# A change to a kernel

A Trainium2 kernel in raw Bass for eight cores. Each change is traced through the code before it is run; then its result is given, and at the end why.

## The inputs

The reference program's inputs, by name, type and shape, before any split over the cores:

~~~text
x: float32 [2, 2048, 512]
ctx_768: float32 [2, 77, 384]
L0_xattn_norm_g: float32 [512]
L0_xattn_norm_b: float32 [512]
L0_xattn_tnorm_g: float32 [384]
L0_xattn_tnorm_b: float32 [384]
L0_xattn_Wq: float32 [512, 512]
L0_xattn_bq: float32 [512]
L0_xattn_Wk: float32 [384, 512]
L0_xattn_bk: float32 [512]
L0_xattn_Wv: float32 [384, 512]
L0_xattn_bv: float32 [512]
L0_ffn_U1: float32 [512, 128]
L0_ffn_V1: float32 [128, 2048]
L0_ffn_b1: float32 [2048]
L0_ffn_U2: float32 [2048, 128]
L0_ffn_V2: float32 [128, 512]
L0_ffn_b2: float32 [512]
~~~

## The kernel

This version passes the check below.

~~~python
from contextlib import ExitStack
import numpy as np
import concourse.bass as bass
from concourse import mybir
ALU = mybir.AluOpType
ACT = mybir.ActivationFunctionType
AX = mybir.AxisListType
F32 = mybir.dt.float32
F32R = mybir.dt.float32r
P = 128
CORES = 8
EPS = 1e-5
HEADS = 16
DMA = 16
VECS = (("ng", 4), ("nb", 4), ("tg", 3), ("tb", 3), ("bq", 4), ("bk", 4), ("b1", 16))
def xattn_ffn(nc, x, ctx, vecs, rows, Wq, Wk, Wv, U1, V1, U2, V2, out):
    TB, D = x.shape
    N, L = ctx.shape
    F = V1.shape[1]
    RANK = V2.shape[0]
    HD = D // HEADS
    DC, LC, FC, TT = D // P, L // P, F // P, TB // P
    J = P // HD
    G = HEADS // J
    TH = TB // 2
    FP = FC // 2
    SCALE = float(HD) ** -0.5
    RING = 3
    HOLD = 3
    assert TB == 512 and D == 512 and RANK == P and J == 4 and DC == G
    with ExitStack() as stack:
        def sb(name, shape, dt=F32):
            return stack.enter_context(nc.sbuf_tensor(name, shape, dt))
        def sem(name):
            return stack.enter_context(nc.semaphore(name))
        xs = sb("xs", [P, TT, D])
        xn = sb("xn", [P, TT, D])
        x1 = sb("x1", [P, TT, D])
        xt = sb("xt", [P, DC, TB])
        wq = sb("wq", [P, G, DC * P])
        xth = sb("xth", [P, DC, TH], F32R)
        xtl = sb("xtl", [P, DC, TH], F32R)
        wqs = sb("wqs", [P, 2, G, DC * P], F32R)
        wk = sb("wk", [P, LC, D])
        wv = sb("wv", [P, LC, D])
        u1 = sb("u1", [P, DC, RANK])
        u1_chunks = sb("u1_chunks", [P, RANK])
        v1 = sb("v1", [P, F])
        u2 = sb("u2", [P, FC, RANK])
        v2 = sb("v2", [P, D])
        qh = sb("qh", [P, G, TB], F32R)
        ql = sb("ql", [P, G, TB], F32R)
        kf = sb("kf", [P, G, N])
        kbd = sb("kbd", [P, G, J * N], F32R)
        kh = sb("kh", [P, G, N], F32R)
        kl = sb("kl", [P, G, N], F32R)
        c_raw = sb("c_raw", [N, L])
        c_nrm = sb("c_nrm", [N, L])
        c_t = sb("c_t", [P, LC, N])
        vs = sb("vs", [N, D])
        ones = sb("ones", [N, G, HD])
        w = sb("w", [N, 2, HEADS, TH])
        yt = sb("yt", [P, 2, G, TH])
        mid = sb("mid", [P, 2, TB], F32R)
        mid2 = sb("mid2", [P, 2, TB], F32R)
        v2s = sb("v2s", [P, 2, D], F32R)
        v1s = sb("v1s", [P, 2, F], F32R)
        row_v = sb("row_v", [N, D])
        row_o = sb("row_o", [P, D])
        vec = sb("vec", [P, sum(n for _, n in VECS)])
        ident = sb("ident", [P, P])
        select_raw = sb("select_raw", [P, G])
        mhalf = sb("mhalf", [P, 2])
        inv_d = sb("inv_d", [P, 1])
        bks = sb("bks", [P, G])
        table = sb("table", [P, 1])
        mneg = sb("mneg", [P, TT, P])
        mneg_t = sb("mneg_t", [P, TB], F32R)
        select = sb("select", [P, G, N], F32R)
        rinv = sb("rinv", [P, TT, HEADS])
        cst = sb("cst", [N, 6]); cmv = sb("cmv", [N, 2]); cvar = sb("cvar", [N, 1]); crs = sb("crs", [N, 1])
        st1 = sb("st1", [P, TT, 6]); mv1 = sb("mv1", [P, TT, 2]); var1 = sb("var1", [P, TT]); rs1 = sb("rs1", [P, TT])
        st2 = sb("st2", [P, TT, 6]); mv2 = sb("mv2", [P, TT, 2]); var2 = sb("var2", [P, TT]); rs2 = sb("rs2", [P, TT])
        y = xn
        u2s = wqs[:].rearrange("p s g (f r) -> p s (g f) r", r=RANK)
        hs = (qh, ql)
        x1b = xn
        x1t = xt
        sums = wk[:, 0, :].rearrange("p (a t) -> p a t", a=2)
        p_sb, mid_f = wk[:, 1, :], wk[:, 2, :]
        h = wv[:, 0:2, :]
        xo = xs
        col, at = {}, 0
        for name, n in VECS:
            col[name] = vec[:, at:at + n]
            at += n
        quad = stack.enter_context(nc.psum_tensor("quad", [P, J, 512], F32))
        high = [stack.enter_context(nc.psum_tensor(f"bank{i}", [P, 512], F32))[:] for i in range(J, 8)]
        bank = [quad[:, i, :] for i in range(J)] + high
        ctx_bank, key_bank, val_bank, mean_bank = bank[5], bank[4], bank[6], bank[5]
        turn_bank = [bank[0:2], bank[4:6]]
        q_bank = [[bank[6], bank[7], bank[6], bank[7]], [bank[7], bank[6], bank[7], bank[6]]]
        max_bank = [bank[0:4], [bank[4], bank[5], bank[4], bank[5]]]
        turned_max = [bank[0], bank[7]]
        y_bank = [[bank[4], bank[5]], [bank[5], bank[0]]]
        sum_bank = [bank[6], bank[6]]
        yb_bank = [[bank[7], bank[4]], [bank[3], bank[0]]]
        back_bank = [[bank[1], bank[2]], [bank[5], bank[3]]]
        p_bank = [bank[7], bank[0]]
        rsb_bank = [bank[1], bank[5]]
        h_bank = [bank[4], bank[7], bank[1]]
        u2_bank = [bank[2], bank[6]]
        out_bank = [bank[3], bank[0], bank[5], bank[2]]
        ctx_in = sem("ctx_in"); vec_in = sem("vec_in"); rowv_in = sem("rowv_in"); rowo_in = sem("rowo_in")
        x_in = [sem(f"x_in{t}") for t in range(TT)]
        wq_in = [sem(f"wq_in{g}") for g in range(G)]
        wk_in = [sem(f"wk_in{c}") for c in range(LC)]
        wv_in = sem("wv_in"); u1_in = sem("u1_in"); v1_in = sem("v1_in"); u2_in = sem("u2_in"); v2_in = sem("v2_in")
        out_done = sem("out_done")
        consts = sem("consts"); ident_done = sem("ident_done"); zeroed = sem("zeroed"); ones_done = sem("ones_done")
        select_sum = sem("select_sum"); select_done = sem("select_done")
        ctx_step = sem("ctx_step"); ctx_rstd = sem("ctx_rstd"); ctx_norm = sem("ctx_norm")
        ct_full = sem("ct_full"); ct_done = sem("ct_done")
        st1_done = sem("st1_done"); mv1_done = sem("mv1_done"); ln1_var = sem("ln1_var"); ln1_rstd = sem("ln1_rstd")
        norm_done = sem("norm_done"); xt_full = sem("xt_full"); xt_act = sem("xt_act"); xt_dve = sem("xt_dve")
        xth_done = sem("xth_done"); xtl_done = sem("xtl_done"); wq_hi = sem("wq_hi"); wq_lo = sem("wq_lo")
        k_full = sem("k_full"); bks_done = sem("bks_done"); kf_done = sem("kf_done")
        kh_done = sem("kh_done"); kbd_dve = sem("kbd_dve"); kbd_act = sem("kbd_act"); kl_done = sem("kl_done")
        v_full = sem("v_full"); v_done = sem("v_done")
        u1_sum = sem("u1_sum"); mean_full = sem("mean_full"); u1_done = sem("u1_done")
        q_full = sem("q_full"); q_hi = sem("q_hi"); q_lo = sem("q_lo")
        max_full = sem("max_full"); max_done = sem("max_done"); mt_full = sem("mt_full"); mt_done = sem("mt_done")
        sc_full = sem("sc_full"); exp_done = sem("exp_done")
        y_full = sem("y_full"); sum_full = sem("sum_full"); yt_done = sem("yt_done"); sums_done = sem("sums_done")
        sb_full = sem("sb_full"); yb_full = sem("yb_full"); rinv_done = sem("rinv_done"); div_done = sem("div_done")
        x1_done = sem("x1_done"); st2_done = sem("st2_done"); mv2_done = sem("mv2_done")
        ln2_var = sem("ln2_var"); ln2_rstd = sem("ln2_rstd"); rsb_full = sem("rsb_full")
        back_full = sem("back_full"); x1t_done = sem("x1t_done")
        p_full = sem("p_full"); p_copy = sem("p_copy"); mid_f_done = sem("mid_f_done"); mid_hi = sem("mid_hi")
        mid_done = sem("mid_done")
        v1_hi = sem("v1_hi"); v1_lo = sem("v1_lo"); u2_hi = sem("u2_hi"); u2_lo = sem("u2_lo")
        h_full = sem("h_full"); gelu_done = sem("gelu_done"); h_hi_act = sem("h_hi_act"); h_hi_dve = sem("h_hi_dve")
        h_lo = sem("h_lo"); h_used = sem("h_used")
        mid2_hi = sem("mid2_hi"); mid2_done = sem("mid2_done"); v2_hi = sem("v2_hi"); v2_lo = sem("v2_lo"); x1b_done = sem("x1b_done"); out_full = sem("out_full"); out_sum = sem("out_sum")
        def half_cols(half):
            return slice(TH * half, TH * (half + 1))
        def tile_cols(t):
            return slice(P * t, P * (t + 1))
        block = stack.enter_context(nc.Block())
        @block.sync
        def _(sp):
            sp.dma_start(c_raw[:], ctx).then_inc(ctx_in, DMA)
            for t in range(2):
                sp.dma_start(xs[:, t, :], x[P * t:P * (t + 1), :]).then_inc(x_in[t], DMA)
            sp.dma_start(vec[:], vecs).then_inc(vec_in, DMA)
            for c in range(LC):
                sp.dma_start(wk[:, c, :], Wk[:, c, :]).then_inc(wk_in[c], DMA)
            for g in range(G):
                sp.dma_start(wq[:, g, :], Wq[g]).then_inc(wq_in[g], DMA)
            for t in range(2, TT):
                sp.dma_start(xs[:, t, :], x[P * t:P * (t + 1), :]).then_inc(x_in[t], DMA)
            sp.dma_start(wv[:], Wv).then_inc(wv_in, DMA)
            sp.dma_start(row_v[:], rows[:, 0:D].to_broadcast([N, D])).then_inc(rowv_in, DMA)
            sp.dma_start(u1[:], U1).then_inc(u1_in, DMA)
            sp.dma_start(v1[:], V1).then_inc(v1_in, DMA)
            sp.dma_start(u2[:], U2).then_inc(u2_in, DMA)
            sp.dma_start(v2[:], V2).then_inc(v2_in, DMA)
            sp.dma_start(row_o[:], rows[:, D:2 * D].to_broadcast([P, D])).then_inc(rowo_in, DMA)
            for t in range(TT):
                sp.wait_ge(out_sum, t + 1)
                sp.dma_start(out[P * t:P * (t + 1), :], xo[:, t, :]).then_inc(out_done, DMA)
            sp.wait_ge(out_done, DMA * TT)
        @block.tensor
        def _(pe):
            def warm_up(n):
                pe.wait_ge(ident_done, 1)
                for _ in range(n):
                    pe.matmul(bank[7][:, 0:P], ident[:], ident[:], start=True, stop=True)
            def turn_context():
                pe.wait_ge(ctx_norm, 1)
                for c in range(LC):
                    mm = pe.transpose(ctx_bank[:, N * c:N * (c + 1)], c_nrm[:, P * c:P * (c + 1)], ident[0:N, 0:N])
                mm.then_inc(ct_full, 1)
            def turn(t):
                half, i = divmod(t, 2)
                pe.wait_ge(norm_done, t + 1)
                if t == 2:
                    pe.wait_ge(ct_done, LC)
                    pe.wait_ge(kf_done, 1)
                for c in range(DC):
                    o = turn_bank[half][c // 2]
                    at = TH * (c % 2) + P * i
                    mm = pe.transpose(o[:, at:at + P], xn[:, t, P * c:P * (c + 1)], ident[:])
                    if c % 2 == 1:
                        mm.then_inc(xt_full, 1)
            def keys(c):
                pe.wait_ge(wk_in[c], DMA)
                pe.wait_ge(ct_done, c + 1)
                for g in range(G):
                    mm = pe.matmul(key_bank[:, N * g:N * (g + 1)], wk[:, c, P * g:P * (g + 1)], c_t[:, c, :],
                                   start=(c == 0 and g == 0), stop=(c == LC - 1 and g == G - 1))
                if c == LC - 1:
                    mm.then_inc(k_full, 1)
            def values(c):
                if c == 0:
                    pe.wait_ge(wv_in, DMA)
                    pe.wait_ge(q_lo, G - 1)
                mm = pe.matmul(val_bank[0:N, :], c_t[:, c, :], wv[:, c, :], start=(c == 0), stop=(c == LC - 1))
                if c == LC - 1:
                    mm.then_inc(v_full, 1)
            def mean_u1():
                pe.wait_ge(u1_sum, 1)
                pe.wait_ge(xth_done, DC)
                pe.wait_ge(xt_dve, 4)
                pe.matmul(mean_bank[:, 0:RANK], inv_d[:].to_broadcast([P, P]), u1_chunks[:], start=True,
                          stop=True).then_inc(mean_full, 1)
            def project_q(half, g):
                o = q_bank[half][g]
                n = G * half + g
                if half == 0:
                    pe.wait_ge(wq_in[g], DMA)
                if half == 1 and g == 1:
                    pe.wait_ge(v_done, 1)
                if n >= 2:
                    pe.wait_ge(q_lo, G if n == G else n - 1)
                if half == 0:
                    for i, c in enumerate((0, 2, 1, 3)):
                        if g == 0:
                            pe.wait_ge(xt_dve if c >= 2 else xt_act, i // 2 + 1)
                        mm = pe.matmul(o[:, 0:TH], wq[:, g, P * c:P * (c + 1)], xt[:, c, 0:TH],
                                       start=(i == 0), stop=(i == DC - 1))
                else:
                    pe.wait_ge(wq_hi, g + 1)
                    for c in range(DC):
                        if g == 0:
                            pe.wait_ge(xth_done, c + 1)
                        pe.matmul(o[:, 0:TH], wqs[:, 0, g, P * c:P * (c + 1)], xth[:, c, :], start=(c == 0), stop=False)
                    pe.wait_ge(wq_lo, g + 1)
                    for c in range(DC):
                        pe.matmul(o[:, 0:TH], wqs[:, 1, g, P * c:P * (c + 1)], xth[:, c, :], start=False, stop=False)
                    if g == 0:
                        pe.wait_ge(xtl_done, 1)
                    for c in range(DC):
                        mm = pe.matmul(o[:, 0:TH], wqs[:, 0, g, P * c:P * (c + 1)], xtl[:, c, :], start=False,
                                       stop=(c == DC - 1))
                mm.then_inc(q_full, 1)
            def max_pass(half, g, k):
                t, s = 2 * half + k, 2 * g + k
                pe.wait_ge(q_hi, G * half + g + 1)
                if half == 0 and s == 0:
                    pe.wait_ge(kbd_dve, 2)
                    pe.wait_ge(kbd_act, 2)
                if half == 1 and s == 0:
                    pe.wait_ge(u1_done, 1)
                deep = 4 if half == 0 else 2
                if s >= deep:
                    pe.wait_ge(max_done, 2 * G * half + s + 1 - deep)
                pe.matmul(max_bank[half][s % 4][:, 0:J * N], qh[:, g, tile_cols(t)], kbd[:, g, :],
                          start=True, stop=True).then_inc(max_full, 1)
            def turn_max(half):
                pe.wait_ge(max_done, 2 * G * (half + 1))
                if half == 1:
                    pe.wait_ge(q_lo, 2 * G)
                for k in range(2):
                    mm = pe.transpose(turned_max[half][:, P * k:P * (k + 1)], mneg[:, 2 * half + k, :], ident[:])
                mm.then_inc(mt_full, 1)
            def scores(half, pair):
                if half or pair:
                    pe.wait_ge(exp_done, G * half + 2 * pair)
                if pair == 0:
                    pe.wait_ge(mt_done, half + 1)
                    pe.wait_ge(q_lo, G * half + G)
                if half == 0 and pair == 0:
                    pe.wait_ge(select_done, 1)
                    pe.wait_ge(kl_done, 1)
                tokens = half_cols(half)
                for i in range(2):
                    g = 2 * pair + i
                    at = slice(TH * i, TH * (i + 1))
                    for j in range(J):
                        r = slice(HD * j, HD * (j + 1))
                        pe.matmul(quad[0:N, j, at], kbd[r, g, N * j:N * (j + 1)], qh[r, g, tokens], start=True, stop=False)
                    for j in range(J):
                        r = slice(HD * j, HD * (j + 1))
                        pe.matmul(quad[0:N, j, at], kl[r, g, :], qh[r, g, tokens], start=False, stop=False)
                    for j in range(J):
                        r = slice(HD * j, HD * (j + 1))
                        pe.matmul(quad[0:N, j, at], kbd[r, g, N * j:N * (j + 1)], ql[r, g, tokens], start=False, stop=False)
                    for j in range(J):
                        r = slice(HD * j, HD * (j + 1))
                        mm = pe.matmul(quad[0:N, j, at], select[r, g, :], mneg_t[r, tokens], start=False, stop=True)
                mm.then_inc(sc_full, 1)
            def weights_values(half, g):
                pe.wait_ge(exp_done, G * half + (g + 1 if half == 0 or g < 2 else G))
                if half == 0 and g == 0:
                    pe.wait_ge(v_done, 1)
                    pe.wait_ge(ones_done, G)
                    pe.wait_ge(max_done, 4 * G)
                    pe.wait_ge(q_lo, 2 * G)
                if half == 1 and g == 0:
                    pe.wait_ge(rinv_done, 2)
                at = slice(TH * (g % 2), TH * (g % 2 + 1))
                for j in range(J):
                    hd = J * g + j
                    mm = pe.matmul(y_bank[half][g // 2][HD * j:HD * (j + 1), at], vs[:, HD * hd:HD * (hd + 1)],
                                   w[:, half, hd, :], start=True, stop=True)
                if g % 2:
                    mm.then_inc(y_full, 1)
                for j in range(J):
                    hd = J * g + j
                    mm = pe.matmul(sum_bank[half][HD * j:HD * (j + 1), 0:TH], ones[:, g, :], w[:, half, hd, :],
                                   start=(g == 0), stop=(g == G - 1))
                if g == G - 1:
                    mm.then_inc(sum_full, 1)
            def turn_y(half):
                pe.wait_ge(sums_done, half + 1)
                for k in range(2):
                    mm = pe.transpose(sum_bank[half][:, P * k:P * (k + 1)], sums[:, half, P * k:P * (k + 1)], ident[:])
                mm.then_inc(sb_full, 1)
                pe.wait_ge(yt_done, 2 * half + 2)
                if half == 0:
                    pe.wait_ge(mt_done, 2)
                for k in range(2):
                    for g in range(G):
                        mm = pe.transpose(yb_bank[half][k][:, P * g:P * (g + 1)], yt[:, half, g, P * k:P * (k + 1)],
                                          ident[:])
                    mm.then_inc(yb_full, 1)
            def turn_back(t):
                half, k = divmod(t, 2)
                if half == 0:
                    pe.wait_ge(exp_done, 2 * G)
                pe.wait_ge(x1_done, t + 1)
                for c in range(DC):
                    mm = pe.transpose(back_bank[half][k][:, P * c:P * (c + 1)], x1[:, t, P * c:P * (c + 1)], ident[:])
                mm.then_inc(back_full, 1)
            def down1(half):
                pe.wait_ge(x1t_done, 2 * half + 2)
                if half == 0:
                    pe.wait_ge(u1_done, 1)
                for c in range(DC):
                    mm = pe.matmul(p_bank[half][:, 0:TH], u1[:, c, :], x1t[:, c, half_cols(half)],
                                   start=(c == 0), stop=(c == DC - 1))
                mm.then_inc(p_full, 1)
            def spread_rstd(half):
                pe.wait_ge(ln2_rstd, half + 1)
                for k in range(2):
                    t = 2 * half + k
                    mm = pe.matmul(rsb_bank[half][:, P * k:P * (k + 1)], rs2[:, t:t + 1].to_broadcast([P, P]), ident[:],
                                   start=True, stop=True)
                mm.then_inc(rsb_full, 1)
            def hidden(half, pair):
                n = FP * half + pair
                if pair == 0:
                    pe.wait_ge(mid_hi, half + 1)
                if n == 0:
                    pe.wait_ge(v1_lo, 4)
                if n >= RING:
                    pe.wait_ge(gelu_done, 2 * (n + 1 - RING))
                for i in range(2):
                    cols = slice(P * (2 * pair + i), P * (2 * pair + i + 1))
                    o = h_bank[n % RING][:, TH * i:TH * (i + 1)]
                    pe.matmul(o, v1s[:, 0, cols], mid[:, 0, half_cols(half)], start=True, stop=False)
                    pe.matmul(o, v1s[:, 1, cols], mid[:, 0, half_cols(half)], start=False, stop=False)
                    if pair == 0:
                        pe.wait_ge(mid_done, half + 1)
                    mm = pe.matmul(o, v1s[:, 0, cols], mid[:, 1, half_cols(half)], start=False, stop=True)
                mm.then_inc(h_full, 1)
            def down2_hi(half, pair):
                n = FP * half + pair
                if half == 0:
                    pe.wait_ge(h_hi_act, pair + 1)
                else:
                    pe.wait_ge(h_hi_dve, pair + 1)
                if n == 0:
                    pe.wait_ge(u2_lo, 4)
                o = u2_bank[half][:, 0:TH]
                for i in range(2):
                    f = 2 * pair + i
                    for part in range(2):
                        pe.matmul(o, u2s[:, part, f, :], hs[0][:, n % HOLD, TH * i:TH * (i + 1)],
                                  start=(f == 0 and part == 0), stop=False)
            def down2_lo(half, pair):
                n = FP * half + pair
                o = u2_bank[half][:, 0:TH]
                pe.wait_ge(h_lo, n + 1)
                for i in range(2):
                    f = 2 * pair + i
                    mm = pe.matmul(o, u2s[:, 0, f, :], hs[1][:, n % HOLD, TH * i:TH * (i + 1)],
                                   start=False, stop=(f == FC - 1))
                mm.then_inc(h_used, 1)
            def up2(t):
                pe.wait_ge(mid2_hi, t + 1)
                if t == 0:
                    pe.wait_ge(v2_lo, 1)
                    pe.wait_ge(mid_done, 2)
                pe.matmul(out_bank[t][:], mid2[:, 0, tile_cols(t)], v2s[:, 0, :], start=True, stop=False)
                pe.matmul(out_bank[t][:], mid2[:, 0, tile_cols(t)], v2s[:, 1, :], start=False, stop=False)
                pe.wait_ge(mid2_done, t + 1)
                pe.matmul(out_bank[t][:], mid2[:, 1, tile_cols(t)], v2s[:, 0, :], start=False, stop=True).then_inc(out_full, 1)
            warm_up(10)
            warm_up(1)
            turn_context()
            warm_up(1)
            warm_up(1)
            warm_up(1)
            warm_up(1)
            warm_up(1)
            keys(0)
            warm_up(1)
            keys(1)
            turn(0)
            turn(1)
            keys(2)
            project_q(0, 0)
            warm_up(1)
            project_q(0, 1)
            max_pass(0, 0, 0)
            project_q(0, 2)
            max_pass(0, 0, 1)
            turn(2)
            max_pass(0, 1, 0)
            max_pass(0, 1, 1)
            max_pass(0, 2, 0)
            turn(3)
            values(0)
            project_q(0, 3)
            max_pass(0, 2, 1)
            values(1)
            values(2)
            max_pass(0, 3, 0)
            mean_u1()
            max_pass(0, 3, 1)
            project_q(1, 0)
            project_q(1, 1)
            max_pass(1, 0, 0)
            turn_max(0)
            max_pass(1, 0, 1)
            project_q(1, 2)
            max_pass(1, 1, 0)
            scores(0, 0)
            max_pass(1, 1, 1)
            max_pass(1, 2, 0)
            project_q(1, 3)
            max_pass(1, 2, 1)
            max_pass(1, 3, 0)
            max_pass(1, 3, 1)
            scores(0, 1)
            turn_max(1)
            weights_values(0, 0)
            weights_values(0, 1)
            scores(1, 0)
            weights_values(0, 2)
            weights_values(0, 3)
            scores(1, 1)
            turn_y(0)
            weights_values(1, 0)
            weights_values(1, 1)
            turn_back(0)
            turn_back(1)
            weights_values(1, 2)
            weights_values(1, 3)
            down1(0)
            spread_rstd(0)
            turn_y(1)
            hidden(0, 0)
            hidden(0, 1)
            hidden(0, 2)
            turn_back(2)
            hidden(0, 3)
            turn_back(3)
            hidden(0, 4)
            down2_hi(0, 0)
            down2_lo(0, 0)
            down2_hi(0, 1)
            hidden(0, 5)
            down2_lo(0, 1)
            down2_hi(0, 2)
            down2_lo(0, 2)
            down2_hi(0, 3)
            hidden(0, 6)
            down2_lo(0, 3)
            hidden(0, 7)
            down1(1)
            spread_rstd(1)
            down2_hi(0, 4)
            down2_lo(0, 4)
            down2_hi(0, 5)
            down2_lo(0, 5)
            down2_hi(0, 6)
            hidden(1, 0)
            hidden(1, 1)
            down2_lo(0, 6)
            hidden(1, 2)
            down2_hi(0, 7)
            hidden(1, 3)
            hidden(1, 4)
            down2_hi(1, 0)
            down2_lo(0, 7)
            down2_lo(1, 0)
            hidden(1, 5)
            down2_hi(1, 1)
            down2_lo(1, 1)
            hidden(1, 6)
            down2_hi(1, 2)
            down2_lo(1, 2)
            down2_hi(1, 3)
            down2_lo(1, 3)
            hidden(1, 7)
            up2(0)
            down2_hi(1, 4)
            down2_lo(1, 4)
            down2_hi(1, 5)
            down2_lo(1, 5)
            down2_hi(1, 6)
            down2_lo(1, 6)
            down2_hi(1, 7)
            down2_lo(1, 7)
            up2(1)
            up2(2)
            up2(3)
        @block.scalar
        def _(act):
            def exp_table():
                act.wait_ge(consts, 1)
                act.activation(table[:], mhalf[:, 0:1], ACT.Exp)
            def gelu_table():
                act.activation(table[:], mhalf[:, 0:1], ACT.Gelu_apprx_tanh)
            def context():
                act.wait_ge(vec_in, DMA)
                act.wait_ge(ct_full, 1)
                for c in range(LC):
                    act.activation(c_t[:, c, :], ctx_bank[:, N * c:N * (c + 1)], ACT.Identity, bias=col["tb"][:, c:c + 1],
                                   scale=col["tg"][:, c:c + 1]).then_inc(ct_done, 1)
            def key_block(j):
                act.wait_ge(kh_done, 1)
                act.wait_ge(zeroed, 1)
                act.activation(kbd[HD * j:HD * (j + 1), :, N * j:N * (j + 1)], kh[HD * j:HD * (j + 1), :, :],
                               ACT.Copy).then_inc(kbd_act, 1)
            def turned():
                act.wait_ge(xt_full, 3)
                for c in range(2):
                    act.activation(xt[:, c, half_cols(0)], turn_bank[0][0][:, TH * c:TH * (c + 1)], ACT.Identity,
                                   bias=col["nb"][:, c:c + 1], scale=col["ng"][:, c:c + 1]).then_inc(xt_act, 1)
            def turned_hi(c):
                if c < 2:
                    act.wait_ge(xt_full, 7)
                else:
                    act.wait_ge(xt_dve, 4)
                act.activation(xth[:, c, :], turn_bank[1][c // 2][:, TH * (c % 2):TH * (c % 2 + 1)], ACT.Identity,
                               bias=col["nb"][:, c:c + 1], scale=col["ng"][:, c:c + 1]).then_inc(xth_done, 1)
            def query_weight_hi(g):
                act.wait_ge(wq_in[g], DMA)
                act.activation(wqs[:, 0, g, :], wq[:, g, :], ACT.Copy).then_inc(wq_hi, 1)
            def query(half, g):
                act.wait_ge(q_full, G * half + g + 1)
                act.activation(qh[:, g, half_cols(half)], q_bank[half][g][:, 0:TH], ACT.Identity,
                               bias=col["bq"][:, g:g + 1]).then_inc(q_hi, 1)
            def exponent(half, g):
                act.wait_ge(sc_full, 2 * half + g // 2 + 1)
                act.activation(w[:, half, J * g:J * (g + 1), :], quad[0:N, :, TH * (g % 2):TH * (g % 2 + 1)],
                               ACT.Exp).then_inc(exp_done, 1)
            def lift(half, i):
                act.wait_ge(y_full, 2 * half + i + 1)
                act.activation(yt[:, half, 2 * i:2 * i + 2, :], y_bank[half][i][:].rearrange("p (g t) -> p g t", g=2),
                               ACT.Copy).then_inc(yt_done, 1)
            def turned_back(t):
                half, k = divmod(t, 2)
                act.wait_ge(back_full, t + 1)
                act.activation(x1t[:, :, tile_cols(t)], back_bank[half][k][:].rearrange("p (c t) -> p c t", c=DC),
                               ACT.Copy).then_inc(x1t_done, 1)
            def copy_p(half):
                act.wait_ge(p_full, half + 1)
                act.activation(p_sb[:, half_cols(half)], p_bank[half][:, 0:TH], ACT.Copy).then_inc(p_copy, 1)
            def weight_hi(part):
                cols = slice(D * part, D * (part + 1))
                act.wait_ge(v1_in, DMA)
                act.activation(v1s[:, 0, cols], v1[:, cols], ACT.Copy).then_inc(v1_hi, 1)
            def weight3_hi():
                act.wait_ge(v2_in, DMA)
                act.activation(v2s[:, 0, :], v2[:], ACT.Copy).then_inc(v2_hi, 1)
            def weight2_hi(part):
                four = slice(4 * part, 4 * (part + 1))
                act.wait_ge(u2_in, DMA)
                act.wait_ge(q_full, G + part + 1)
                act.activation(u2s[:, 0, four, :], u2[:, four, :], ACT.Copy).then_inc(u2_hi, 1)
            def gelu(half, pair):
                n = FP * half + pair
                act.wait_ge(h_full, n + 1)
                if n >= 2:
                    act.wait_ge(h_lo, n - 1)
                for i in range(2):
                    f = 2 * pair + i
                    act.activation(h[:, n % 2, TH * i:TH * (i + 1)], h_bank[n % RING][:, TH * i:TH * (i + 1)],
                                   ACT.Gelu_apprx_tanh, bias=col["b1"][:, f:f + 1]).then_inc(gelu_done, 1)
            def round_h(pair):
                act.wait_ge(gelu_done, 2 * pair + 2)
                if pair >= HOLD:
                    act.wait_ge(h_used, pair + 1 - HOLD)
                act.activation(hs[0][:, pair % HOLD, :], h[:, pair % 2, :], ACT.Copy).then_inc(h_hi_act, 1)
            exp_table()
            context()
            query_weight_hi(0)
            turned()
            key_block(2)
            query(0, 0)
            key_block(3)
            query_weight_hi(1)
            query_weight_hi(2)
            query_weight_hi(3)
            query(0, 1)
            query(0, 2)
            turned_hi(0)
            turned_hi(1)
            turned_hi(2)
            turned_hi(3)
            query(0, 3)
            query(1, 0)
            query(1, 1)
            weight2_hi(0)
            weight2_hi(1)
            query(1, 2)
            weight_hi(0)
            exponent(0, 0)
            exponent(0, 1)
            query(1, 3)
            weight2_hi(2)
            weight_hi(1)
            exponent(0, 2)
            exponent(0, 3)
            lift(0, 0)
            weight3_hi()
            weight_hi(2)
            exponent(1, 0)
            exponent(1, 1)
            weight2_hi(3)
            lift(0, 1)
            exponent(1, 2)
            exponent(1, 3)
            lift(1, 0)
            weight_hi(3)
            turned_back(0)
            turned_back(1)
            lift(1, 1)
            copy_p(0)
            gelu_table()
            gelu(0, 0)
            round_h(0)
            gelu(0, 1)
            turned_back(2)
            round_h(1)
            gelu(0, 2)
            round_h(2)
            gelu(0, 3)
            round_h(3)
            gelu(0, 4)
            round_h(4)
            turned_back(3)
            gelu(0, 5)
            gelu(0, 6)
            round_h(5)
            copy_p(1)
            round_h(6)
            gelu(0, 7)
            round_h(7)
            gelu(1, 0)
            gelu(1, 1)
            gelu(1, 2)
            gelu(1, 3)
            gelu(1, 4)
            gelu(1, 5)
            gelu(1, 6)
            gelu(1, 7)
        @block.vector
        def _(dve):
            def select_sums():
                dve.wait_ge(ident_done, 1)
                dve.tensor_reduce(select_raw[:], ident[:].rearrange("p (j i) -> p i j", j=J)[:, 0:G, :], AX.X,
                                  ALU.add).then_inc(select_sum, 1)
            def context_stats():
                dve.wait_ge(ctx_in, DMA)
                dve.bn_stats(cst[:], c_raw[:]).then_inc(ctx_step, 1)
            def context_variance():
                dve.wait_ge(ctx_step, 1)
                dve.bn_aggr(cmv[:], cst[:]).then_inc(ctx_step, 1)
            def context_eps():
                dve.wait_ge(ctx_step, 2)
                dve.tensor_scalar(cvar[:], cmv[:, 1:2], EPS, None, ALU.add).then_inc(ctx_step, 1)
            def context_normalise():
                dve.wait_ge(ctx_rstd, 1)
                dve.tensor_scalar(c_nrm[:], c_raw[:], cmv[:, 0:1], crs[:], ALU.subtract, ALU.mult).then_inc(ctx_norm, 1)
            def key_bias():
                dve.wait_ge(vec_in, DMA)
                dve.tensor_scalar(bks[:], col["bk"], SCALE, None, ALU.mult).then_inc(bks_done, 1)
            def keys_out():
                dve.wait_ge(k_full, 1)
                dve.wait_ge(bks_done, 1)
                dve.scalar_tensor_tensor(out=kf[:], in0=key_bank[:, 0:G * N].rearrange("p (g n) -> p g n", g=G), scalar=SCALE,
                                         in1=bks[:].unsqueeze(2).to_broadcast([P, G, N]), op0=ALU.mult,
                                         op1=ALU.add).then_inc(kf_done, 1)
            def keys_hi():
                dve.wait_ge(kf_done, 1)
                dve.tensor_copy(kh[:], kf[:]).then_inc(kh_done, 1)
            def key_block(j):
                dve.wait_ge(kh_done, 1)
                dve.wait_ge(zeroed, 1)
                dve.tensor_copy(kbd[HD * j:HD * (j + 1), :, N * j:N * (j + 1)],
                                kh[HD * j:HD * (j + 1), :, :]).then_inc(kbd_dve, 1)
            def u1_sums():
                dve.wait_ge(u1_in, DMA)
                dve.tensor_reduce(u1_chunks[:], u1[:].rearrange("p c n -> p n c"), AX.X, ALU.add).then_inc(u1_sum, 1)
            def u1_centred():
                dve.wait_ge(mean_full, 1)
                dve.tensor_tensor(u1[:], u1[:], mean_bank[:, 0:RANK].unsqueeze(1).to_broadcast([P, DC, RANK]),
                                  ALU.subtract).then_inc(u1_done, 1)
            def values_out():
                dve.wait_ge(v_full, 1)
                dve.wait_ge(rowv_in, DMA)
                dve.tensor_tensor(vs[:], val_bank[0:N, :], row_v[:], ALU.add).then_inc(v_done, 1)
            def stats1(t):
                dve.wait_ge(x_in[t], DMA)
                dve.bn_stats(st1[:, t, :], xs[:, t, :]).then_inc(st1_done, 1)
            def aggregate1(t):
                dve.wait_ge(st1_done, t + 1)
                dve.bn_aggr(mv1[:, t, :], st1[:, t, :]).then_inc(mv1_done, 1)
            def variance1(t):
                dve.wait_ge(mv1_done, t + 1)
                dve.tensor_scalar(var1[:, t:t + 1], mv1[:, t, 1:2], 1.0 + EPS, EPS * EPS, ALU.mult, ALU.add).then_inc(ln1_var, 1)
            def normalise(t):
                dve.wait_ge(ln1_rstd, t + 1)
                dve.tensor_scalar(xn[:, t, :], xs[:, t, :], mv1[:, t, 0:1], rs1[:, t:t + 1], ALU.subtract,
                                  ALU.mult).then_inc(norm_done, 1)
            def turned(half):
                dve.wait_ge(xt_full, 4 * half + 4)
                for c in range(2, DC):
                    dve.tensor_scalar(xt[:, c, half_cols(half)], turn_bank[half][1][:, TH * (c - 2):TH * (c - 1)],
                                      col["ng"][:, c:c + 1], col["nb"][:, c:c + 1], ALU.mult, ALU.add).then_inc(xt_dve, 1)
            def turned_low(c):
                dve.wait_ge(xth_done, 2)
                dve.tensor_scalar(xt[:, c, TH:TB], turn_bank[1][0][:, TH * c:TH * (c + 1)],
                                  col["ng"][:, c:c + 1], col["nb"][:, c:c + 1], ALU.mult, ALU.add).then_inc(xt_dve, 1)
            def tokens_lo():
                dve.wait_ge(xth_done, DC)
                dve.wait_ge(xt_dve, 6)
                dve.tensor_tensor(xtl[:], xt[:, :, TH:TB], xth[:], ALU.subtract).then_inc(xtl_done, 1)
            def query_lo(half, g):
                n = G * half + g
                dve.wait_ge(q_hi, n + 1)
                dve.scalar_tensor_tensor(out=ql[:, g, half_cols(half)], in0=q_bank[half][g][:, 0:TH],
                                         scalar=col["bq"][:, g:g + 1], in1=qh[:, g, half_cols(half)], op0=ALU.add,
                                         op1=ALU.subtract).then_inc(q_lo, 1)
            def reduce_max(half, g, k):
                t, s = 2 * half + k, 2 * g + k
                if s == 0 and half == 0:
                    dve.wait_ge(zeroed, 2)
                dve.wait_ge(max_full, 2 * G * half + s + 1)
                dve.tensor_reduce(mneg[:, t, g:g + HD * (J - 1) + 1:HD],
                                  max_bank[half][s % 4][:, 0:J * N].rearrange("p (j n) -> p j n", j=J), AX.X, ALU.max,
                                  negate=True).then_inc(max_done, 1)
            def turned_max_copy(half):
                dve.wait_ge(mt_full, half + 1)
                dve.tensor_copy(mneg_t[:, half_cols(half)], turned_max[half][:, 0:TH]).then_inc(mt_done, 1)
            def sums_copy(half):
                dve.wait_ge(sum_full, half + 1)
                dve.tensor_copy(sums[:, half, :], sum_bank[half][:, 0:TH]).then_inc(sums_done, 1)
            def invert(half):
                dve.wait_ge(sb_full, half + 1)
                for k in range(2):
                    dve.reciprocal(rinv[:, 2 * half + k, :].rearrange("p (g j) -> p g j", j=J),
                                   sum_bank[half][:, P * k:P * (k + 1)].rearrange("p (j i) -> p i j", j=J)[:, 0:G, :]).then_inc(rinv_done, 1)
            def divide(t):
                half, k = divmod(t, 2)
                dve.wait_ge(rinv_done, t + 1)
                dve.wait_ge(yb_full, t + 1)
                dve.tensor_tensor(y[:, t, :].rearrange("p (h d) -> p h d", d=HD),
                                  yb_bank[half][k][:].rearrange("p (h d) -> p h d", d=HD),
                                  rinv[:, t, :].unsqueeze(2).to_broadcast([P, HEADS, HD]), ALU.mult).then_inc(div_done, 1)
            def residual(t):
                dve.wait_ge(div_done, t + 1)
                dve.tensor_tensor(x1[:, t, :], xs[:, t, :], y[:, t, :], ALU.add).then_inc(x1_done, 1)
            def stats2(t):
                dve.wait_ge(x1_done, t + 1)
                dve.bn_stats(st2[:, t, :], x1[:, t, :]).then_inc(st2_done, 1)
            def aggregate2(t):
                dve.wait_ge(st2_done, t + 1)
                dve.bn_aggr(mv2[:, t, :], st2[:, t, :]).then_inc(mv2_done, 1)
            def variance2(half):
                two = slice(2 * half, 2 * half + 2)
                dve.wait_ge(mv2_done, 2 * half + 2)
                dve.tensor_scalar(var2[:, two], mv2[:, two, 1], EPS, None, ALU.add).then_inc(ln2_var, 1)
            def middle(half):
                cols = half_cols(half)
                dve.wait_ge(p_copy, half + 1)
                dve.wait_ge(rsb_full, half + 1)
                dve.tensor_tensor(mid_f[:, cols], rsb_bank[half][:, 0:TH], p_sb[:, cols], ALU.mult).then_inc(mid_f_done, 1)
            def middle_hi(half):
                cols = half_cols(half)
                dve.wait_ge(mid_f_done, half + 1)
                dve.tensor_copy(mid[:, 0, cols], mid_f[:, cols]).then_inc(mid_hi, 1)
            def middle_lo(half):
                cols = half_cols(half)
                dve.wait_ge(mid_hi, half + 1)
                dve.tensor_tensor(mid[:, 1, cols], mid_f[:, cols], mid[:, 0, cols], ALU.subtract).then_inc(mid_done, 1)
            def split_hi(pair):
                n = FP + pair
                dve.wait_ge(gelu_done, 2 * n + 2)
                dve.wait_ge(h_used, n + 1 - HOLD)
                dve.tensor_copy(hs[0][:, n % HOLD, :], h[:, n % 2, :]).then_inc(h_hi_dve, 1)
            def split(half, pair):
                n = FP * half + pair
                dve.wait_ge(h_hi_dve if half else h_hi_act, pair + 1)
                dve.tensor_tensor(hs[1][:, n % HOLD, :], h[:, n % 2, :], hs[0][:, n % HOLD, :],
                                  ALU.subtract).then_inc(h_lo, 1)
            def middle2(t):
                half = t // 2
                dve.wait_ge(h_used, FP * (half + 1))
                at = P * (t % 2)
                dve.tensor_copy(mid2[:, 0, tile_cols(t)], u2_bank[half][:, at:at + P]).then_inc(mid2_hi, 1)
            def middle2_lo(t):
                at = P * (t % 2)
                dve.wait_ge(mid2_hi, t + 1)
                dve.tensor_tensor(mid2[:, 1, tile_cols(t)], u2_bank[t // 2][:, at:at + P], mid2[:, 0, tile_cols(t)],
                                  ALU.subtract).then_inc(mid2_done, 1)
            def result(t):
                dve.wait_ge(x1b_done, t + 1)
                dve.wait_ge(out_full, t + 1)
                dve.tensor_tensor(xo[:, t, :], out_bank[t][:], x1b[:, t, :], ALU.add).then_inc(out_sum, 1)
            context_stats()
            context_variance()
            context_eps()
            stats1(0)
            context_normalise()
            aggregate1(0)
            stats1(1)
            variance1(0)
            key_bias()
            normalise(0)
            aggregate1(1)
            variance1(1)
            normalise(1)
            turned(0)
            keys_out()
            keys_hi()
            key_block(0)
            stats1(2)
            key_block(1)
            aggregate1(2)
            query_lo(0, 0)
            variance1(2)
            stats1(3)
            aggregate1(3)
            normalise(2)
            variance1(3)
            select_sums()
            query_lo(0, 1)
            reduce_max(0, 0, 0)
            normalise(3)
            query_lo(0, 2)
            reduce_max(0, 0, 1)
            reduce_max(0, 1, 0)
            turned(1)
            u1_sums()
            turned_low(0)
            turned_low(1)
            reduce_max(0, 1, 1)
            reduce_max(0, 2, 0)
            query_lo(0, 3)
            tokens_lo()
            values_out()
            reduce_max(0, 2, 1)
            u1_centred()
            reduce_max(0, 3, 0)
            reduce_max(0, 3, 1)
            query_lo(1, 0)
            reduce_max(1, 0, 0)
            turned_max_copy(0)
            reduce_max(1, 0, 1)
            query_lo(1, 1)
            reduce_max(1, 1, 0)
            query_lo(1, 2)
            reduce_max(1, 1, 1)
            reduce_max(1, 2, 0)
            reduce_max(1, 2, 1)
            query_lo(1, 3)
            reduce_max(1, 3, 0)
            reduce_max(1, 3, 1)
            turned_max_copy(1)
            sums_copy(0)
            invert(0)
            divide(0)
            divide(1)
            residual(0)
            residual(1)
            stats2(0)
            stats2(1)
            aggregate2(0)
            sums_copy(1)
            aggregate2(1)
            variance2(0)
            middle(0)
            middle_hi(0)
            invert(1)
            middle_lo(0)
            divide(2)
            residual(2)
            divide(3)
            residual(3)
            split(0, 0)
            stats2(2)
            aggregate2(2)
            split(0, 1)
            stats2(3)
            aggregate2(3)
            variance2(1)
            split(0, 2)
            split(0, 3)
            split(0, 4)
            split(0, 5)
            middle(1)
            middle_hi(1)
            middle_lo(1)
            split(0, 6)
            split(0, 7)
            split_hi(0)
            split(1, 0)
            split_hi(1)
            split(1, 1)
            middle2(0)
            split_hi(2)
            middle2(1)
            split(1, 2)
            split_hi(3)
            split(1, 3)
            split_hi(4)
            split(1, 4)
            middle2_lo(0)
            split_hi(5)
            split(1, 5)
            split_hi(6)
            split(1, 6)
            split_hi(7)
            middle2_lo(1)
            split(1, 7)
            result(0)
            middle2(2)
            middle2(3)
            middle2_lo(2)
            middle2_lo(3)
            result(1)
            result(2)
            result(3)
        @block.gpsimd
        def _(pool):
            def constants():
                pool.memset(mhalf[:], -0.5).then_inc(consts, 1)
                pool.memset(ident[:], 0.0).then_inc(consts, 1)
                pool.memset(inv_d[:], 1.0 / D)
            def identity():
                pool.wait_ge(consts, 2)
                pool.affine_select(out=ident[:], in_=ident[:], compare_op=ALU.not_equal, fill=1.0, base=0,
                                   pattern=[[-1, P]], channel_multiplier=1).then_inc(ident_done, 1)
            def clear_keys():
                pool.memset(kbd[:].bitcast(F32), 0.0).then_inc(zeroed, 1)
            def clear_maxima():
                pool.memset(mneg[:], 0.0).then_inc(zeroed, 1)
            def context_rstd():
                pool.wait_ge(ctx_step, 3)
                pool.tensor_tensor(crs[:], cvar[:], mhalf[0:N, 0:1], ALU.pow).then_inc(ctx_rstd, 1)
            def rstd1(t):
                pool.wait_ge(ln1_var, t + 1)
                pool.tensor_tensor(rs1[:, t:t + 1], var1[:, t:t + 1], mhalf[:, 0:1], ALU.pow).then_inc(ln1_rstd, 1)
            def rstd2(half):
                two = slice(2 * half, 2 * half + 2)
                pool.wait_ge(ln2_var, half + 1)
                pool.tensor_tensor(rs2[:, two], var2[:, two], mhalf[:], ALU.pow).then_inc(ln2_rstd, 1)
            def ones_columns():
                pool.memset(ones[:], 0.0).then_inc(zeroed, 1)
                pool.wait_ge(zeroed, 3)
                for g in range(G):
                    pool.memset(ones[:, g, g:g + 1], 1.0).then_inc(ones_done, 1)
            def selector():
                pool.wait_ge(select_sum, 1)
                pool.tensor_copy(select[:], select_raw[:].unsqueeze(2).to_broadcast([P, G, N])).then_inc(select_done, 1)
            def keys_lo():
                pool.wait_ge(kh_done, 1)
                pool.tensor_tensor(kl[:], kf[:], kh[:], ALU.subtract).then_inc(kl_done, 1)
            def query_weight_lo(g):
                pool.wait_ge(wq_hi, g + 1)
                pool.tensor_tensor(wqs[:, 1, g, :], wq[:, g, :], wqs[:, 0, g, :], ALU.subtract).then_inc(wq_lo, 1)
            def weight_lo(part):
                cols = slice(D * part, D * (part + 1))
                pool.wait_ge(v1_hi, part + 1)
                pool.tensor_tensor(v1s[:, 1, cols], v1[:, cols], v1s[:, 0, cols], ALU.subtract).then_inc(v1_lo, 1)
            def weight3_lo():
                pool.wait_ge(v2_hi, 1)
                pool.tensor_tensor(v2s[:, 1, :], v2[:], v2s[:, 0, :], ALU.subtract).then_inc(v2_lo, 1)
            def weight2_lo(part):
                four = slice(4 * part, 4 * (part + 1))
                pool.wait_ge(u2_hi, part + 1)
                pool.tensor_tensor(u2s[:, 1, four, :], u2[:, four, :], u2s[:, 0, four, :], ALU.subtract).then_inc(u2_lo, 1)
            def bias2(t):
                if t == 0:
                    pool.wait_ge(rowo_in, DMA)
                pool.wait_ge(x1_done, t + 1)
                pool.tensor_tensor(x1b[:, t, :], x1[:, t, :], row_o[:], ALU.add).then_inc(x1b_done, 1)
            constants()
            identity()
            context_rstd()
            rstd1(0)
            clear_keys()
            rstd1(1)
            query_weight_lo(0)
            rstd1(2)
            clear_maxima()
            rstd1(3)
            ones_columns()
            query_weight_lo(1)
            keys_lo()
            query_weight_lo(2)
            selector()
            weight2_lo(0)
            query_weight_lo(3)
            weight_lo(0)
            weight2_lo(1)
            weight3_lo()
            weight2_lo(2)
            weight_lo(1)
            weight_lo(2)
            bias2(0)
            weight2_lo(3)
            weight_lo(3)
            rstd2(0)
            bias2(1)
            rstd2(1)
            bias2(2)
            bias2(3)
def build():
    nc = bass.Bass("TRN2", target_bir_lowering=False, num_devices=CORES)
    shapes = [("x", (512, 512)), ("ctx", (77, 384)), ("vecs", (P, sum(n for _, n in VECS))), ("rows", (1, 1024)),
              ("Wq", (4, P, 512)), ("Wk", (P, 3, 512)), ("Wv", (P, 3, 512)), ("U1", (P, 4, 128)), ("V1", (P, 2048)),
              ("U2", (P, 16, 128)), ("V2", (P, 512))]
    args = [nc.dram_tensor(f"in_{n}", s, F32, kind="ExternalInput").ap() for n, s in shapes]
    args.append(nc.dram_tensor("out", (512, 512), F32, kind="ExternalOutput").ap())
    xattn_ffn(nc, *args)
    return nc
def kernel(**inputs):
    from concourse.bass_utils import run_bass_kernel_spmd
    a = {n: np.asarray(v) for n, v in inputs.items()}
    att, ffn = "L0_xattn_", "L0_ffn_"
    x, ctx = a["x"], a["ctx_768"]
    B, T, D = x.shape
    per_batch = CORES // B
    TB = T // per_batch
    def chunked(w):
        return w.reshape(-1, P, w.shape[1]).transpose(1, 0, 2)
    vec_of = {"ng": att + "norm_g", "nb": att + "norm_b", "tg": att + "tnorm_g", "tb": att + "tnorm_b",
              "bq": att + "bq", "bk": att + "bk", "b1": ffn + "b1"}
    wq = chunked(a[att + "Wq"]).reshape(P, -1, D // P, P).transpose(2, 0, 1, 3).reshape(D // P, P, D)
    shared = {
        "vecs": np.concatenate([a[vec_of[n]].reshape(-1, P).T for n, _ in VECS], axis=1),
        "rows": np.concatenate([a[att + "bv"], a[ffn + "b2"]]).reshape(1, -1),
        "Wq": wq, "Wk": chunked(a[att + "Wk"]), "Wv": chunked(a[att + "Wv"]), "U1": chunked(a[ffn + "U1"]),
        "V1": a[ffn + "V1"], "U2": chunked(a[ffn + "U2"]), "V2": a[ffn + "V2"],
    }
    shared = {f"in_{n}": np.ascontiguousarray(v) for n, v in shared.items()}
    maps = []
    for c in range(CORES):
        b, i = divmod(c, per_batch)
        maps.append({"in_x": np.ascontiguousarray(x[b, TB * i:TB * (i + 1)]), "in_ctx": np.ascontiguousarray(ctx[b]), **shared})
    r = run_bass_kernel_spmd(build(), maps, core_ids=list(range(CORES)))
    return np.stack([r.results[c]["out"] for c in range(CORES)]).reshape(B, T, D)
~~~

## The check

Each version is built for the chip and then run in the instruction-level simulator with its race detector on. The run must end, and the outputs must be finite and agree with the reference within bounds. A version can fail by a data race, a semaphore race, a deadlock, NaN or inf, wrong values, a read of memory that it has not written, or a refusal by the build. The simulator fills memory that was never written with NaN and refuses most reads of bytes that still belong to an earlier tile.

## Change 1, to the kernel above

~~~diff
--- before.py
+++ after.py
@@ -97,10 +97,10 @@
         quad = stack.enter_context(nc.psum_tensor("quad", [P, J, 512], F32))
         high = [stack.enter_context(nc.psum_tensor(f"bank{i}", [P, 512], F32))[:] for i in range(J, 8)]
         bank = [quad[:, i, :] for i in range(J)] + high
-        ctx_bank, key_bank, val_bank, mean_bank = bank[5], bank[4], bank[6], bank[5]
+        ctx_bank, key_bank, val_bank, mean_bank = bank[5], bank[4], bank[7], bank[5]
         turn_bank = [bank[0:2], bank[4:6]]
-        q_bank = [[bank[6], bank[7], bank[6], bank[7]], [bank[7], bank[6], bank[7], bank[6]]]
-        max_bank = [bank[0:4], [bank[4], bank[5], bank[4], bank[5]]]
+        q_bank = [[bank[7], bank[6], bank[7], bank[6]], [bank[6], bank[7], bank[6], bank[7]]]
+        max_bank = [2 * bank[0:4], 3 * bank[4:6] + 2 * [bank[5]]]
         turned_max = [bank[0], bank[7]]
         y_bank = [[bank[4], bank[5]], [bank[5], bank[0]]]
         sum_bank = [bank[6], bank[6]]
@@ -175,7 +175,7 @@
             def warm_up(n):
                 pe.wait_ge(ident_done, 1)
                 for _ in range(n):
-                    pe.matmul(bank[7][:, 0:P], ident[:], ident[:], start=True, stop=True)
+                    pe.matmul(bank[2][:, 0:P], ident[:], ident[:], start=True, stop=True)
             def turn_context():
                 pe.wait_ge(ctx_norm, 1)
                 for c in range(LC):
@@ -252,10 +252,10 @@
                     pe.wait_ge(kbd_act, 2)
                 if half == 1 and s == 0:
                     pe.wait_ge(u1_done, 1)
-                deep = 4 if half == 0 else 2
+                deep = 4 if half == 0 else 2 if s < 6 else 1
                 if s >= deep:
                     pe.wait_ge(max_done, 2 * G * half + s + 1 - deep)
-                pe.matmul(max_bank[half][s % 4][:, 0:J * N], qh[:, g, tile_cols(t)], kbd[:, g, :],
+                pe.matmul(max_bank[half][s][:, 0:J * N], qh[:, g, tile_cols(t)], kbd[:, g, :],
                           start=True, stop=True).then_inc(max_full, 1)
             def turn_max(half):
                 pe.wait_ge(max_done, 2 * G * (half + 1))
@@ -295,8 +295,10 @@
                 if half == 0 and g == 0:
                     pe.wait_ge(v_done, 1)
                     pe.wait_ge(ones_done, G)
+                    pe.wait_ge(max_done, 2 * G + 5)
+                    pe.wait_ge(q_lo, 2 * G - 1)
+                if half == 0 and g == 2:
                     pe.wait_ge(max_done, 4 * G)
-                    pe.wait_ge(q_lo, 2 * G)
                 if half == 1 and g == 0:
                     pe.wait_ge(rinv_done, 2)
                 at = slice(TH * (g % 2), TH * (g % 2 + 1))
@@ -754,7 +756,7 @@
                     dve.wait_ge(zeroed, 2)
                 dve.wait_ge(max_full, 2 * G * half + s + 1)
                 dve.tensor_reduce(mneg[:, t, g:g + HD * (J - 1) + 1:HD],
-                                  max_bank[half][s % 4][:, 0:J * N].rearrange("p (j n) -> p j n", j=J), AX.X, ALU.max,
+                                  max_bank[half][s][:, 0:J * N].rearrange("p (j n) -> p j n", j=J), AX.X, ALU.max,
                                   negate=True).then_inc(max_done, 1)
             def turned_max_copy(half):
                 dve.wait_ge(mt_full, half + 1)
~~~

### Trace

1. The diff, in order.
 - `val_bank` moves from bank 6 to bank 7.
 - `q_bank` swaps 6 and 7. Half 0 is now 7,6,7,6 and half 1 is 6,7,6,7.
 - `max_bank` becomes two lists of eight. Half 0 is 0,1,2,3,0,1,2,3 and half 1 is 4,5,4,5,4,5,5,5.
 - `warm_up` writes bank 2 instead of bank 7.
 - `deep` becomes 1 for half 1 with s of 6 or 7, and the index `s % 4` becomes `s` on PE.
 - `weights_values(0, 0)` waits for `max_done` 13 and `q_lo` 7 instead of 16 and 8. The wait for 16 moves to g == 2.
 - `reduce_max` on DVE uses index `s`.

2. List construction. `bank` is a Python list, since `[quad...] + high` makes one, so `2 * bank[0:4]` has 8 entries. `3 * bank[4:6] + 2 * [bank[5]]` has 6 + 2 = 8. s = 2g + k runs 0..7, so both indices stay in range. PE and DVE read the same list with the same s. The conditional parses as 4, else (2 if s < 6 else 1).

3. `warm_up` in bank 2. Does it hit live data? The last call, `warm_up(1)`, stands between `project_q(0, 0)` and `project_q(0, 1)`. Data written before then: turn(0) and turn(1) in banks 0 and 1, keys in bank 4, context in bank 5, q(0,0) in bank 7. The first other writer of bank 2 is `max_pass(0, 1, 0)` (s = 2), later on the same PE queue, where matmuls complete in program order, and with `start=True`. No engine reads bank 2 before that. ACT and DVE read banks 0 and 1 in `turned`, which are different banks. Leaving warm-ups in bank 7 would have overwritten q(0,0), and the move avoids this.

4. Projections, n = 0..7 in banks 7,6,7,6,6,7,6,7. The wait is `q_lo` G if n == G, else n - 1.
 - n=2 (bank 7) waits q_lo 1, so n=0 is read.
 - n=3 (bank 6) waits q_lo 2, so n=1 is read.
 - n=4 (bank 6) waits q_lo 4, so n=3 is read.
 - n=5 (bank 7) waits q_lo 4 and `v_done`; n=2 and the values are read.
 - n=6 (bank 6) waits 5, covering n=4.
 - n=7 (bank 7) waits 6, covering n=5.
 Each `query_lo` waits on `q_hi`, so a q_lo count also covers the ACT read, and ACT and DVE never read one product's bank at once.

5. Values in bank 7. `values(0)` waits `q_lo` 3, so q(0,2), the last bank 7 product, has been read by both engines. Does anything touch bank 7 while the group is open? Between values(0) and values(2) PE issues `project_q(0, 3)` in bank 6 and `max_pass(0, 2, 1)`, s=5, in bank 1. The group's written bits therefore survive. `values_out` reads bank 7 and raises `v_done`; the next bank 7 writer is n=5, which waits for it. ACT meanwhile reads bank 6 for queries (0,3) and (1,0), so no same-bank pair arises with DVE's values read.

6. Half 0 maxima. The bank per s is what `s % 4` gave, deep is 4, and s=4 waits `max_done` 1. s=7 waits 4, so s=3 has been read. `turn_max(0)` in bank 0 waits 8.

7. Half 1 maxima, counts base 8.
 - s=0 in bank 4 waits `u1_done`. The turned tokens in banks 4 and 5 have been read: `project_q(1, 0)` waited on `xth_done` 4 and `xtl_done`, and `tokens_lo` itself waited on `xt_dve` 6. The mean in bank 5 is read by `u1_centred`.
 - s=2 in bank 4 waits 9, so s=0 is read. s=4 in bank 4 waits 11, so s=2 is read. s=5 in bank 5 waits 12, so s=3 is read.
 - s=6 in bank 5 waits 8+6+1-1 = 14, so s=5 is read.
 - s=7 in bank 5 waits 15, so s=6 is read.
 All are ordered.

8. Does the tighter depth close a cycle? PE at `max_pass(1, 3, 0)` needs max_done 14, which is `reduce_max(1, 2, 1)`. On DVE that stands before `query_lo(1, 3)` and needs max_full 14, already issued. PE at `max_pass(1, 3, 1)` needs 15, `reduce_max(1, 3, 0)`, behind `query_lo(1, 3)`, which needs q_hi 8. ACT's `query(1, 3)` follows exponent(0,0) and (0,1), needing sc_full 1 from `scores(0, 0)`, and q_full 8 from `project_q(1, 3)`. PE issues both earlier. `scores(0, 0)` needs mt_done 1, and DVE's `turned_max_copy(0)` sits behind `reduce_max(1, 0, 0)`, whose product PE issued before `turn_max(0)`. It also needs `kl_done` and `select_done`, whose Pool queue is unaltered. No cycle.

9. Relaxed waits in `weights_values`. For g=0,1 y goes to bank 4 and sums to bank 6. The last bank 4 maximum is s=4, reduction number 8+5 = 13, equal to the new wait. The last bank 6 product is n=6, covered by q_lo 7. For g=2 y goes to bank 5, whose last maximum is number 16, and that wait is placed at g == 2. In addition `turn_max(1)`, earlier on PE, already waits `max_done` 16 and `q_lo` 8, so the weaker waits expose nothing.

10. Later tenants. `turn_max(1)` writes bank 7, last holding n=7; it waits q_lo 8. `turn_y(0)` writes bank 7 after `mt_done` 2, and bank 4 after `yt_done` 2. Those two y transposes precede `p_bank[0]` (bank 7) and `h_bank[0]` (bank 4), and the waits of the latter are unchanged. `weights_values(1, 0)` writes bank 5 after turn_y(0)'s yt_done 2. Scores in banks 0 to 3 still follow `mt_done` 1, after every half 0 maximum and bank 0's turned copy.

11. Operand legality: all replacements are fp32 PSUM banks of the same [P, 512] shape, each matmul output lies in one bank, and Pool gets no PSUM operand. No SBUF changes.

12. Weighing. No fault was found. The riskiest accesses are the shared use of bank 7 by values and q(1,1), closed by `pe.wait_ge(v_done, 1)`, and bank 5 for s=6,7, closed by deep = 1 in `pe.wait_ge(max_done, 2 * G * half + s + 1 - deep)`. The version is expected to pass.

Verdict before the run: it passes the check (chance of passing: 96 in 100).

### Result

The version passed the check.

## Why change 1 passed

A near version failed with a data race:

~~~text
PsumBankConflict: PSUM bank conflict (core 0): Activation READ(bank7) and the earlier PE WRITE(bank7) both use PSUM bank 7, partitions 0-31, and nothing orders them: the earlier instruction is PE instruction #45 and engine Activation is only synchronized with PE instructions through #44.
Prior Instruction I-144 :  PE Matmult out=[dt.float32@bank7_set:[[512, 128], [1, 128]]] in=[dt.float32@ident_set:[[128, 128], [1, 128]], dt.float32@ident_set:[[128, 128], [1, 128]]] start_tensor_calc=True stop_tensor_calc=True tile_size=(128, 128) tile_position=(0, 0) 
[cut]
~~~

From that version to this one:

~~~diff
--- before.py
+++ after.py
@@ -176,5 +176,5 @@
                 pe.wait_ge(ident_done, 1)
                 for _ in range(n):
-                    pe.matmul(bank[7][:, 0:P], ident[:], ident[:], start=True, stop=True)
+                    pe.matmul(bank[2][:, 0:P], ident[:], ident[:], start=True, stop=True)
             def turn_context():
                 pe.wait_ge(ctx_norm, 1)
~~~

The place most likely to break is the warm-up's bank. The change makes `q_bank[0][0]` bank 7, and `warm_up(1)` stands between `project_q(0, 0)` and `project_q(0, 1)`. ACT's `query(0, 0)` reads that bank after only `act.wait_ge(q_full, G * half + g + 1)`, here 1, raised by the last matmul of `project_q(0, 0)`.

Counting PE matmuls and transposes: 11 warm-ups, 3 context transposes, 5 warm-ups, 4 for `keys(0)`, 1 warm-up, 4 for `keys(1)`, 8 for the two turns, 4 for `keys(2)`, 4 for the projection. That makes 44, so the warm-up is #45. The near version's message names PE #45 writing bank 7 and ACT synchronized only through #44.

The one differing line, `pe.matmul(bank[2][:, 0:P], ident[:], ident[:], start=True, stop=True)`, moves that write away. Bank 2 has no earlier tenant. Its next writer, `max_pass(0, 1, 0)`, follows on the same PE queue with `start=True`, and the Trainium skill's TensorE page says matmuls complete in program order.

In the passing kernel the warm-ups also wrote bank 7, but the first product sat in bank 6. `project_q(0, 1)` took bank 7 only after the last warm-up.

The rule is the message's, and the skill's PSUM page agrees: two engines on one bank and quadrant must be ordered.

The trace in hindsight. The forecast was right. Step 3 decided it: it found the last warm-up after q(0,0) in bank 7, and showed bank 2 empty until s = 2. Steps 4 and 5 recount correctly: the `q_lo` thresholds 1, 2, 4, 4, 5, 6 each cover the previous tenant, and `v_done` guards bank 7 before n=5. Step 12 ranked other accesses as riskiest, while the near version shows the warm-up bank was the sharper edge; step 3 had already closed it. The pass settles the deadlock doubt of step 8 in the simulator. Behaviour on a chip is not run.

To carry over. When a change permutes the PSUM banks of real products, check filler matmuls too: one issued after a product into its bank is not covered by the semaphore the reader waits on.
